# A change to a kernel

A Trainium2 kernel in raw Bass. Each change is traced through the code before it is run; then its result is given, and at the end why.

## The inputs

The reference program's inputs, by name, type and shape:

~~~text
x: float32 [3125, 256]
src: int32 [53125]
dst: int32 [53125]
edge_attr_10: float32 [53125, 10]
edge_attr_4: float32 [53125, 4]
L0_gnn_Wq: float32 [256, 256]
L0_gnn_bq: float32 [256]
L0_gnn_Wk: float32 [256, 256]
L0_gnn_bk: float32 [256]
L0_gnn_Wv: float32 [256, 256]
L0_gnn_bv: float32 [256]
L0_gnn_Ws: float32 [256, 256]
L0_gnn_bs: float32 [256]
L0_mix_Wqkv: float32 [1536, 256]
L0_mix_Wout: float32 [256, 512]
L0_mix_bout: float32 [256]
L0_ffn_gate_w: float32 [256, 8]
L0_ffn_gate_b: float32 [8]
L0_ffn_w1: float32 [8, 256, 1024]
L0_ffn_b1: float32 [8, 1024]
L0_ffn_w2: float32 [8, 1024, 256]
L0_ffn_b2: float32 [8, 256]
L1_gnn_w_00_0: float32 [64, 64]
L1_gnn_w_11_0: float32 [64, 64]
L1_gnn_w_01_1: float32 [64, 64]
L1_gnn_w_10_1: float32 [64, 64]
L1_gnn_fc_w1: float32 [10, 64]
L1_gnn_fc_w2: float32 [64, 1]
L1_mix_Wq: float32 [256, 256]
L1_mix_bq: float32 [256]
L1_mix_Wk: float32 [256, 256]
L1_mix_bk: float32 [256]
L1_mix_Wv: float32 [256, 256]
L1_mix_bv: float32 [256]
L1_mix_Wfc: float32 [256, 256]
L1_mix_bfc: float32 [256]
L1_ffn_W_gat: float32 [256, 16]
L1_ffn_att_src: float32 [4, 4]
L1_ffn_att_dst: float32 [4, 4]
L1_ffn_b_gat: float32 [16]
L1_ffn_ln_gamma: float32 [16]
L1_ffn_ln_beta: float32 [16]
L1_ffn_W1: float32 [4, 256, 512]
L1_ffn_b1: float32 [4, 512]
L1_ffn_W2: float32 [4, 512, 256]
L1_ffn_b2: float32 [4, 256]
L1_ffn_edge_index: int32 [2, 32768]
~~~

## The kernel

This version passes the check below. Parts that the changes do not touch are left out, as marked.

~~~python
import itertools
from contextlib import ExitStack
import concourse.bass as bass
from concourse import mybir
from concourse.bass import ds
F32 = mybir.dt.float32
I32 = mybir.dt.int32
BF = mybir.dt.bfloat16
ALU = mybir.AluOpType
ACT = mybir.ActivationFunctionType
AX = mybir.AxisListType
P = 128
# ... lines 13 to 38 left out
NE = 8
# ... lines 40 to 49 left out
    def link(self, ins):
        self.n += 1
        ins.then_inc(self.sem, 1)
        self.eng.wait_ge(self.sem, self.base + self.n)
# ... lines 54 to 61 left out
    def sb(self, name, shape, dt=F32):
        return self.stack.enter_context(self.nc.sbuf_tensor(name, shape, dt))
# ... lines 64 to 76 left out
def make_constants(nc, k):
    with Scope(nc) as s:
        made = s.sem("constants_made")
        with nc.Block(no_gpsimd_drain=True) as block:
            @block.gpsimd
            def _(pool):
                nc.gpsimd.memset(k.ident[:, :], 0.0).then_inc(made, 1)
                nc.gpsimd.memset(k.ones[:, :], 1.0).then_inc(made, 1)
                nc.gpsimd.memset(k.ones_h[:, :], 1.0).then_inc(made, 1)
                nc.gpsimd.memset(k.upper[:, :], 1.0).then_inc(made, 1)
                nc.gpsimd.iota(k.count_row[:, :], [[1, 512]], base=0, channel_multiplier=0,
                               allow_small_or_imprecise_dtypes=True).then_inc(made, 1)
                nc.gpsimd.iota(k.count_col[:, :], [[P, 4]], base=0, channel_multiplier=1,
                               allow_small_or_imprecise_dtypes=True).then_inc(made, 1)
                nc.gpsimd.iota(k.neg_col[:, :], [[1, 1]], base=0, channel_multiplier=-1,
                               allow_small_or_imprecise_dtypes=True).then_inc(made, 1)
                nc.gpsimd.iota(k.head_i[:, :], [[-1, H1]], base=H1, channel_multiplier=1).then_inc(made, 1)
                nc.gpsimd.memset(k.step_mask[:, :], 1.0).then_inc(made, 1)
                nc.gpsimd.memset(k.head_row[:, :], 0.0).then_inc(made, 1)
                nc.gpsimd.memset(k.armed_dummy[:, :], 0.0).then_inc(k.armed, 1)
                pool.wait_ge(made, 10)
                nc.gpsimd.affine_select(out=k.step_mask[:, :], in_=k.step_mask[:, :], compare_op=ALU.is_gt, fill=0.0,
                                        base=1, pattern=[[-H1, 2 * U]], channel_multiplier=1).then_inc(made, 1)
                nc.gpsimd.affine_select(out=k.head_row[:, :], in_=k.head_row[:, :], compare_op=ALU.not_equal, fill=1.0,
                                        base=0, pattern=[[0, 2 * U], [-1, H1]], channel_multiplier=1).then_inc(made, 1)
                pool.wait_ge(made, 12)
                nc.gpsimd.affine_select(out=k.step_mask[:, :], in_=k.step_mask[:, :], compare_op=ALU.is_gt, fill=0.0,
                                        base=H1, pattern=[[H1, 2 * U]], channel_multiplier=-1).then_inc(made, 1)
                nc.gpsimd.affine_select(out=k.ident[:, :], in_=k.ident[:, :], compare_op=ALU.not_equal, fill=1.0,
                                        base=0, pattern=[[-1, P]], channel_multiplier=1).then_inc(made, 1)
                nc.gpsimd.affine_select(out=k.upper[:, :], in_=k.upper[:, :], compare_op=ALU.is_gt, fill=0.0,
                                        base=0, pattern=[[1, P]], channel_multiplier=-1).then_inc(made, 1)
                nc.gpsimd.iota(k.node_id[:, :], [[P, NB]], base=0, channel_multiplier=1,
                               allow_small_or_imprecise_dtypes=True).then_inc(made, 1)
                pool.wait_ge(made, 16)
            @block.vector
            def _(dve):
                v = nc.vector
                dve.wait_ge(made, 16)
                v.tensor_scalar(k.head_i[:, :], k.head_i[:, :], H1 - 1, None, ALU.bitwise_and).then_inc(made, 1)
                dve.wait_ge(made, 17)
                v.tensor_copy(k.head_col[:, :], k.head_i[:, :]).then_inc(made, 1)
                dve.wait_ge(made, 18)
                v.tensor_scalar(k.head_col[:, :], k.head_col[:, :], 0.0, None, ALU.is_equal).then_inc(made, 1)
                v.tensor_scalar(k.node_mask[:, :], k.node_id[:, :], float(N), None, ALU.is_lt).then_inc(made, 1)
                v.tensor_copy(k.ident_h[:, :], k.ident[:, :]).then_inc(made, 1)
                dve.wait_ge(made, 21)
class Steps:
    def __init__(self, nc, s, k, name, pairs, chunks, groups, e):
# ... lines 126 to 138 left out
        self.rel_h = s.sb(name + "rel_h", [P, groups, P], BF)
        self.link = s.sb(name + "link", [P, 2, groups])
# ... lines 141 to 181 left out
    def widen(self, pe):
        pe.wait_ge(self.cmp_done, 1)
        self.nc.tensor.matmul(self.wide_end[:, 0:self.chunks], self.k.ones[0:1, :], self.end_step[:, :], start=True, stop=True).then_inc(self.spread, 1)
# ... lines 185 to 210 left out
    def cuts_begin(self, dve):
        v, k, c, groups, chunks = self.nc.vector, self.k, self.c, self.groups, self.chunks
        dve.wait_ge(self.spread, 1)
        c.link(v.tensor_tensor(self.below[:, :, :], wide(self.wide_end[:, 0:chunks].unsqueeze(1), [P, groups, chunks]),
                               wide(k.count_col[:, 0:groups].unsqueeze(2), [P, groups, chunks]), ALU.is_lt))
    def cuts_end(self, dve):
# ... lines 217 to 220 left out
        c.link(v.tensor_tensor(cut[:, 2], k.count_col[:, 0:groups], cut[:, 0], ALU.subtract))
# ... lines 222 to 224 left out
        c.link(v.scalar_tensor_tensor(out=cut[:, 5], in0=cut[:, 2], scalar=float(P), in1=cut[:, 4],
                                      op0=ALU.mult, op1=ALU.add))
# ... lines 227 to 246 left out
        c.link(v.scalar_tensor_tensor(out=flags[:, :, :], in0=tmp[:, :, :], scalar=RESET, in1=valid[:, :, :],
                                      op0=ALU.mult, op1=ALU.mult))
# ... lines 249 to 273 left out
def segment_softmax(nc, k, name, groups, heads, score, valid, starts, ends, scale, x1, xnT):
    J = groups * heads // 4
    with Scope(nc) as s:
# ... lines 277 to 292 left out
        with nc.Block(no_gpsimd_drain=True) as block:
# ... lines 294 to 326 left out
            def _(act):
# ... lines 328 to 330 left out
                nc.scalar.activation(x[:, :, :, :], x[:, :, :, :], ACT.Exp, scale=scale).then_inc(gone, 1)
# ... lines 332 to 500 left out
def normed_block(nc, k, act, b, slot, sem):
    nc.scalar.activation(slot, k.X[:, ds(b, 1), :].rearrange("p b d -> p (b d)"), ACT.Identity,
                         bias=k.shift[:, ds(b, 1)], scale=k.rstd[:, ds(b, 1)]).then_inc(sem, 1)
AT_COUNT, AT_CUTS, AT_MARK = 1, 5, 11
def project0(nc, k, pj, q_parts, kv_tab, pairs, e):
    PER = 5
    LASTT = NB // B5 - 1
    with Scope(nc) as s:
        xn = s.sb("p0_xn", [P, B5, D])
        bias = s.sb("p0_bias", [P, 3 * D])
# ... lines 511 to 518 left out
        part = s.sb("p0_part", [P, 3, D], BF)
# ... lines 520 to 533 left out
        with nc.Block(no_gpsimd_drain=True) as block:
            @block.scalar
            def _(act):
# ... lines 537 to 540 left out
                def turn(i, last=False):
                    for j in range(B5):
# ... lines 543 to 547 left out
                        nc.scalar.activation(kv[:, j, 0:K8, :], ps_m[:, 0:K8, :], ACT.Copy).then_inc(k_kept, 1)
# ... lines 549 to 575 left out
                    def link(n, ins):
                        ins.then_inc(split, 1)
                        pool.wait_ge(split, i * (5 * B5) + (n + 1))
# ... lines 579 to 590 left out
            def _(pe):
# ... lines 592 to 628 left out
                for ps, lo, n in ((ps_a, 0, 512), (ps_b, 512, 256)):
                    ins = nc.tensor.matmul(ps[:, 0:n], k.ones[0:1, :], pj.bias_qkv[:, lo:lo + n], start=True, stop=True)
# ... lines 631 to 644 left out
            def _(dve):
# ... lines 646 to 652 left out
                v.tensor_copy(bias[:, 0:512], ps_a[:, :]).then_inc(biased, 1)
                v.tensor_copy(bias[:, 512:768], ps_b[:, 0:D]).then_inc(biased, 1)
# ... lines 655 to 664 left out
                def turn(i, first=False, last=False):
                    c = Chain(dve, chain, i * (PER * B5))
                    for j in range(B5):
                        b = i * B5 + j
                        if not first:
# ... lines 670 to 672 left out
                        v.tensor_tensor(qkv[:, j, 0:512], ps_a[:, :], bias[:, 0:512], ALU.add)
                        v.tensor_tensor(qkv[:, j, 512:768], ps_b[:, 0:D], bias[:, 512:768], ALU.add).then_inc(ab_used, 1)
# ... lines 675 to 705 left out
                turn(0, first=True)
# ... lines 707 to 730 left out
                        ins = nc.tensor.matmul(ps[4 + c][:, 0:D], pj.mix_q[:, q, c * P:(c + 1) * P], t[:, q, :],
                                               start=(q == 0), stop=(q == 3))
                    ins.then_inc(ready, 1)
            @block.vector
            def _(dve):
                v = nc.vector
                for q in range(4):
                    dve.wait_ge(ready, q + 1)
                    v.tensor_copy(t[:, q, :], ps[q][:, 0:D]).then_inc(done, 1)
                for c in range(KC):
                    dve.wait_ge(ready, 5 + c)
                    v.tensor_tensor(k.Ws[:, c, :], k.Ws[:, c, :], ps[4 + c][:, 0:D], ALU.add).then_inc(done, 1)
                v.tensor_tensor(k.bias_s[:, 0:D], k.bias_s[:, 0:D], k.bias_s[:, D:2 * D], ALU.add).then_inc(done, 1)
                dve.wait_ge(done, 7)
def blocks_of(nc, engine, e, i):
    def loaded(row):
        return nc.values_load_multi_w_load_instructions(
            row, engines=(engine,), min_val=0, max_val=NB - 1,
            skip_runtime_bounds_check_because="build_steps clamps every block to 0..NB-1")[1]
    if e.step_row is None:
        return loaded(e.block_row[0:1, ds(i * U, U)])
    of = loaded(e.step_row[0:1, ds(i, 1), 0:U].rearrange("a b u -> a (b u)"))
    return [of[u % 2 * (U // 2) + u // 2] for u in range(U)]
Q4 = U // 2
B16 = 2 * U
RING = 8
AHEAD = 12
def attention(nc, k, e, q_parts, kv_tab, acc):
    HD = D // H1
    W = D + H1
    SCALE = float(HD ** -0.5)
    halves, duos = T1 // Q4, T1 // 2
    batches = -(-T1 // B16)
    NHOT, NEDGE, NROW = 4, 3, 4
# ... lines 765 to 771 stand in the diff
        nothing = s.sb("at_nothing", [P, W], BF)
        first_hot = s.sb("at_first_hot", [P, 2])
        score = s.sb("at_score", [P, 2, B16, H1])
        below = s.sb("at_below", [P, B16, H1])
        flags = s.sb("at_flags", [P, 2, 2, P])
        link = s.sb("at_link", [H1, 2, 2, B16])
        runs = s.sb("at_runs", [P, 2, P])
        corner = s.sb("at_corner", [P, 2, B16])
        ends = s.sb("at_ends", [H1, 2, 36])
        pick = s.sb("at_pick", [P, 2, B16])
        enter = s.sb("at_enter", [P, 2])
        fall = s.sb("at_fall", [H1, 2])
        fade = s.sb("at_fade", [H1, 2])
        fade_diag = s.sb("at_fade_diag", [H1, H1])
        shrink = s.sb("at_shrink", [P, H1])
        ps_q = [s.ps(f"at_q{h}", [P, 2, D]) for h in range(3)]
        ps_a = [s.ps(f"at_a{h}", [P, 2, 512]) for h in range(2)]
        ps_t = s.ps("at_t", [P, 512])
        by_row, by_max = ps_t[:, 0:P], ps_t[:, P:2 * P]
        corners, entering, fading = ps_t[0:H1, 256:256 + 2 * B16], ps_t[:, 320:356], ps_t[:, 384:384 + H1]
        fwd, bwd = runs[:, 0, :], runs[:, 1, :]
        got = [s.sem(f"at_got{h}") for h in range(RING)]
        rowed = [s.sem(f"at_rowed{h}") for h in range(NROW // 2)]
        flagged = [s.sem(f"at_flagged{h}") for h in range(2)]
        (cleared, away, hotted, built, firsted, asked, multiplied, reduced, scored, turned, chain, cornered, crossed, linked, spread, maxed,
         fell, faded, squared, spanned, rescaled, returned, diffed, exped, weighted, summed, added) = (
            s.sem("at_" + q) for q in (
                "cleared", "away", "hotted", "built", "firsted", "asked", "multiplied", "reduced", "scored", "turned", "chain", "cornered",
                "crossed", "linked", "spread", "maxed", "fell", "faded", "squared", "spanned", "rescaled", "returned", "diffed", "exped",
                "weighted", "summed", "added"))
        weighed = s.sem("at_weighed")
        def slot(hh):
            return slice(hh % RING * Q4, hh % RING * Q4 + Q4)
        def halves_of(j):
            return list(range(4 * j, min(4 * j + 4, halves))) if 0 <= j < batches else []
        with nc.Block(no_gpsimd_drain=True) as block:
            @block.gpsimd
            def _(pool):
                for t in range(T1):
                    if t >= RING * Q4:
                        pool.wait_ge(summed, t - RING * Q4 + 1)
                    if t >= AHEAD + 2:
                        pool.wait_ge(multiplied, (t - AHEAD) // 2)
                    nc.gpsimd.indirect_dma_start(
                        out=kv[:, t % (RING * Q4), 0:2 * D], out_offset=None, in_=kv_tab,
                        in_offset=bass.IndirectOffsetOnAxis(ap=e.src[:, t:t + 1], axis=0)).then_inc(got[t // Q4 % RING], 16)
            @block.sync
            def _(sp):
                def rows(d):
                    if 2 * d >= halves:
                        return
                    if d >= NROW // 2:
                        sp.wait_ge(hotted, 2 * d - NROW + 2)
                    h = d % (NROW // 2)
                    sp.dma_start(rel_row[:, 2 * h:2 * h + 2, :].rearrange("p h n -> p (h n)"),
                                 wide(e.rel_rows[d * U:(d + 1) * U, :].rearrange("t e -> (t e)").rearrange("(a n) -> a n", a=1),
                                      [P, U * P])).then_inc(rowed[h], 16)
                for d in range(2):
                    rows(d)
                for j in range(batches):
                    rows(2 * j + 2)
                    if j >= 2:
                        sp.wait_ge(maxed, j - 1)
                    sp.dma_start(flags[:, j % 2].rearrange("p x e -> p (x e)"),
                                 wide(e.flags_tab[j * B16:(j + 1) * B16].rearrange("t x e -> t (x e)").unsqueeze(1),
                                      [B16, H1, 2 * P])).then_inc(flagged[j % 2], 16)
                    sp.dma_start(link[:, j % 2], wide(e.link_tab[:, j * B16:(j + 1) * B16].unsqueeze(0), [H1, 2, B16]),
                                 allow_slow_non_contiguous=True).then_inc(flagged[j % 2], 16)
                    rows(2 * j + 3)
            @block.scalar
# ... lines 842 to 866 stand in the diff
                    if hh:
                        act.wait_ge(built, hh)
                    for u in range(Q4):
                        a(away_e[:, u, :], k.count_row[:, 0:P], ACT.Abs, bias=e.rel[:, hh * Q4 + u:hh * Q4 + u + 1], scale=-1.0).then_inc(away, 1)
                    made[0] += Q4
                    act.wait_ge(away, made[0])
                    if hh >= NEDGE:
                        act.wait_ge(summed, (hh - NEDGE + 1) * Q4)
                    a(hot_e[:, hh % NEDGE], away_e[:, :, :], ACT.Relu, bias=k.ones[:, 0:1], scale=-1.0).then_inc(built, 1)
                def weigh(j, us):
                    hh = 4 * j + 2
                    if hh >= halves:
                        return
                    act.wait_ge(exped, hh + 1)
                    for u in us:
                        for h in range(H1):
# ... lines 883 to 893 stand in the diff
                        a(fade[:, j % 2:j % 2 + 1], fall[:, j % 2:j % 2 + 1], ACT.Exp, scale=SCALE).then_inc(faded, 1)
                    act.wait_ge(diffed, j + 1)
# ... lines 896 to 912 stand in the diff
                def fetch(dd):
                    if dd >= duos:
                        return
                    i = dd // Q4
                    if dd % Q4 == 0:
                        where[i] = nc.values_load_multi_w_load_instructions(
                            e.step_row[0:1, i, :], engines=(mybir.EngineType.PE,), min_val=0, max_val=NB - 1,
                            skip_runtime_bounds_check_because="build_steps clamps every block to 0..NB-1")[1]
                    pe.wait_ge(hotted, dd // 2 + 1)
                    if dd >= 3:
                        pe.wait_ge(multiplied, dd - 2)
                    for u in range(2):
                        t = 2 * dd + u
                        b = where[i][Q4 * u + dd % Q4]
                        for n in range(3):
                            ins = nc.tensor.matmul(ps_q[dd % 3][:, u, :], hot_n[:, t // Q4 % NHOT, t % Q4 * P:(t % Q4 + 1) * P],
                                                   q_parts[:, ds(b, 1), n, :].rearrange("p a d -> p (a d)"), start=(n == 0), stop=(n == 2))
                    ins.then_inc(asked, 1)
                def attend(j, *xs):
                    for x in xs:
                        p = j * U + x
                        if j < 0 or p >= duos:
                            continue
                        if p >= 2:
                            pe.wait_ge(added, p - 1)
                        nc.tensor.matmul(ps_a[p % 2][:, 1, 0:W], nothing[:, 0:P], nothing[:, :], start=True, stop=False, skip_group_check=True)
                        pe.wait_ge(built, p // 2 + 1)
                        if p // 2 % 4 == 2:
                            pe.wait_ge(weighed, Q4 * (p // 8 + 1))
                        else:
                            pe.wait_ge(weighted, p // 8 * 3 + (0, 1, 0, 2)[p // 2 % 4] + 1)
                        for u in range(2):
                            t = 2 * p + u
                            if u == 0:
                                to = ps_a[p % 2][:, 0, 0:W]
                            else:
                                r = nc.s_assert_within(where[p // Q4][U + p % Q4], 0, 1,
                                                       skip_runtime_bounds_check_because="a step's block is its neighbour's or the next one")
                                to = ps_a[p % 2][:, ds(r, 1), 0:W].rearrange("p a w -> p (a w)")
                            nc.tensor.matmul(to, hot_e[:, t // Q4 % NEDGE, t % Q4, :], kv[:, t % (RING * Q4), D:2 * D + H1],
                                             start=(u == 0), stop=(u == 1), skip_group_check=True).then_inc(summed, 1)
                        if p % Q4 == Q4 - 1:
                            del where[p // Q4]
                for x in range(4):
                    fetch(x)
                for j in range(batches + 1):
# ... lines 959 to 961 left out
                    attend(i, 0)
                    fetch(at + 6)
                    attend(i, 1, 2, 3)
                    fetch(at + 7)
                    attend(i, 4, 5)
                    fetch(at + 8)
                    attend(i, 6, 7)
                    fetch(at + 9)
                    fetch(at + 10)
                    if j < batches:
                        pe.wait_ge(scored, j + 1)
                        pe.wait_ge(diffed, j)
                        nc.tensor.transpose(by_row, score[:, j % 2].rearrange("p t h -> p (t h)"), k.ident[:, :]).then_inc(turned, 1)
                    if j < batches:
                        pe.wait_ge(cornered, j + 1)
                        if j >= 2:
                            pe.wait_ge(rescaled, j - 1)
                        nc.tensor.matmul(corners, k.head_col[:, :], corner[:, :, :].rearrange("p a t -> p (a t)"),
                                         start=True, stop=True).then_inc(crossed, 1)
                        pe.wait_ge(linked, j + 1)
                        nc.tensor.matmul(entering, k.head_row[:, :], ends[:, j % 2, :], start=True, stop=True).then_inc(spread, 1)
                        fetch(at + 11)
                        pe.wait_ge(maxed, j + 1)
                        nc.tensor.transpose(by_max, bwd, k.ident[:, :]).then_inc(returned, 1)
                        if j:
                            pe.wait_ge(squared, j)
                            nc.tensor.matmul(fading, k.ones[0:H1, :], fade_diag[:, :], start=True, stop=True).then_inc(spanned, 1)
            @block.vector
            def _(dve):
                v = nc.vector
                c = Chain(dve, chain)
                base = {}
                def load(i):
                    if 0 <= i < T1 // U:
# ... lines 996 to 1001 stand in the diff
                    hh, o = dd // 2, slot(dd // 2).start + dd % 2 * 2
                    dve.wait_ge(got[hh % RING], 16 * Q4 * (hh // RING + 1))
# ... lines 1004 to 1009 stand in the diff
                    hh = S[x]
                    dve.wait_ge(multiplied, 2 * hh + 2)
                    v.tensor_reduce(score[:, hh // 4 % 2, x * Q4:(x + 1) * Q4, :],
                                    kv[:, slot(hh), 0:D].rearrange("p u (h d) -> p u h d", d=HD), AX.X, ALU.add).then_inc(reduced, 1)
                def weight(A, x):
                    if x >= len(A):
                        return
                    hh = A[x]
                    dve.wait_ge(exped, hh + 1)
                    rows = kv[:, slot(hh), D:2 * D].rearrange("p u (h d) -> p u h d", d=HD)
                    v.tensor_tensor(rows, rows, wide(kv[:, slot(hh), 2 * D:2 * D + H1].unsqueeze(3), [P, Q4, H1, HD]),
                                    ALU.mult).then_inc(weighted, 1)
                def add(j, x):
                    p = j * U + x
                    if j < 0 or p >= duos:
                        return
                    dve.wait_ge(summed, 2 * p + 2)
                    if p:
                        dve.wait_ge(added, p)
                    to = acc[:, ds(base[p // Q4][p % Q4], 2), :]
                    v.tensor_tensor(to, to, ps_a[p % 2][:, :, 0:W], ALU.add).then_inc(added, 1)
                def rescale(j):
                    if j < 1 or j >= batches:
                        return
                    b = base[2 * j][0]
                    dve.wait_ge(spanned, j)
                    dve.wait_ge(firsted, j)
                    dve.wait_ge(added, j * U)
                    c.link(v.tensor_scalar(shrink[:, :], fading, first_hot[:, j % 2:j % 2 + 1], None, ALU.mult))
                    wide_row = acc[:, ds(b, 1), 0:D].rearrange("p a (h d) -> p (a h) d", d=HD)
                    row = acc[:, ds(b, 1), D:W].rearrange("p a h -> p (a h)")
                    v.scalar_tensor_tensor(out=row, in0=shrink[:, :], scalar=1.0, in1=row, op0=ALU.add, op1=ALU.mult).then_inc(cleared, 1)
                    v.scalar_tensor_tensor(out=wide_row, in0=wide(shrink[:, :].unsqueeze(2), [P, H1, HD]), scalar=1.0, in1=wide_row,
                                           op0=ALU.add, op1=ALU.mult).then_inc(rescaled, 1)
                v.memset(acc[:, :, :], 0.0).then_inc(cleared, 1)
                v.memset(score[:, :, :, :], 0.0).then_inc(cleared, 1)
# ... lines 1046 to 1051 stand in the diff
                for j in range(batches + 1):
                    S, A, i, at = halves_of(j), halves_of(j - 1), j - 1, U * j
                    last = j == batches
                    h, x = j % 2, score[:, j % 2]
                    load(2 * i)
                    multiply(at + 3)
                    rescale(i)
                    weight(A, 0)
                    reduce(S, 0)
                    weight(A, 1)
                    if 1 <= i < batches:
                        dve.wait_ge(rescaled, i)
                        dve.wait_ge(cleared, 4 + 2 * i)
                    add(i, 0)
                    reduce(S, 1)
                    add(i, 1)
                    load(2 * i + 1)
                    add(i, 2)
                    multiply(at + 4)
                    add(i, 3)
                    multiply(at + 5)
                    weight(A, 3)
                    add(i, 4)
                    reduce(S, 2)
                    add(i, 5)
                    multiply(at + 6)
                    multiply(at + 7)
                    if not last and j:
                        v.tensor_copy(ends[:, h, 0:1], ends[:, 1 - h, B16:B16 + 1]).then_inc(cleared, 1)
                    reduce(S, 3)
                    if not last:
                        dve.wait_ge(reduced, S[-1] + 1)
                        v.tensor_tensor(x, x, wide(e.hole[:, j * B16:(j + 1) * B16].unsqueeze(2), [P, B16, H1]), ALU.add).then_inc(scored, 1)
                    add(i, 6)
                    add(i, 7)
# ... lines 1087 to 1119 left out
def combine0(nc, k, acc, stats):
    with Scope(nc) as s:
        xn = s.sb("c0_xn", [P, B5, D])
        bias = s.sb("c0_bias", [P, D])
# ... lines 1124 to 1130 left out
        with nc.Block(no_gpsimd_drain=True) as block:
# ... lines 1132 to 1138 left out
            def _(pool):
                pool.wait_ge(ready, 1)
                for b in range(NB):
                    pool.wait_ge(normed, b + 1)
                    xb = k.X[:, b, :]
                    nc.gpsimd.tensor_tensor(xb, xb, bias[:, :], ALU.add).then_inc(biased, 1)
            @block.tensor
            def _(pe):
# ... lines 1147 to 1161 left out
                nc.tensor.matmul(ps_o[0][:, 0:D], k.ones[0:1, :], k.bias_s[:, 0:D], start=True, stop=True).then_inc(spread, 1)
# ... lines 1163 to 1169 left out
            def _(dve):
                v = nc.vector
                dve.wait_ge(spread, 1)
                v.tensor_copy(bias[:, :], ps_o[0][:, 0:D]).then_inc(ready, 1)
# ... lines 1174 to 1200 left out
class Experts0:
    def __init__(self, nc, s, a):
        FC = FE // P
        self.nc, self.a = nc, a
        self.space = s.sb("x0_space", [P, 28, U, P], BF)
# ... lines 1206 to 1220 left out
def experts0(nc, k, a, x0, buf, out_buf, pairs, pair, place_i):
# ... lines 1222 to 1224 left out
    with Scope(nc) as s:
# ... lines 1226 to 1238 left out
        with nc.Block(no_gpsimd_drain=True) as block:
# ... lines 1240 to 1301 left out
            def _(act):
                act.sem_inc(h_kept, 2)
                for i in range(0, NE // 2):
                    for j in range(2):
                        e = i * 2 + j
                        for f in range(FC):
                            act.wait_ge(h_done, e * FC + (f + 1))
                            nc.scalar.activation(hid[:, f, :], ps_h[f % 2][:, 0:CAP], ACT.Relu, bias=b1[:, j, f:f + 1]).then_inc(h_kept, 1)
# ... lines 1310 to 1315 left out
            def _(dve):
# ... lines 1317 to 1323 left out
                def turn(i, first=False, last=False):
                    for j in range(2):
# ... lines 1326 to 1328 left out
                        if not first:
# ... lines 1330 to 1334 left out
                turn(0, first=True)
# ... lines 1336 to 1338 left out
def return0(nc, k, out_buf, slot_i, factor, ef, angular, stats, pairs, pair, place_i, x0):
    with Scope(nc) as s:
# ... lines 1341 to 1349 left out
        with nc.Block(no_gpsimd_drain=True) as block:
# ... lines 1351 to 1376 left out
            def _(dve):
# ... lines 1378 to 1383 left out
                for g in range(NB // B5):
                    yg, zg = y[:, g * B5:(g + 1) * B5, :], z[:, g * B5:(g + 1) * B5, :]
                    xg = k.X[:, g * B5:(g + 1) * B5, :]
                    S = [P, B5, D]
                    dve.wait_ge(got[g], 16 * B5)
                    c.link(v.tensor_tensor(yg, yg, wide(factor[:, g * B5:(g + 1) * B5].unsqueeze(2), S), ALU.mult))
                    v.tensor_tensor(m[:, 0], yg, yg, ALU.is_equal)
# ... lines 1391 to 1403 left out
def sort_and_route(nc, k, edge_index, pairs, pair, place_i, buf, slot_i, factor, ef, x0):
# ... lines 1405 to 1409 left out
    with Scope(nc) as s:
        work = ef.h[:, :, :].rearrange("p a q -> p (a q)").bitcast(BF)
        assert 2 * ef.h.shape[1] * ef.h.shape[2] == 4 * U * P
        early = [x[:, :, :].rearrange("p a q -> p (a q)").bitcast(BF).rearrange("p (i u d) -> p i u d", u=U, d=P)
# ... lines 1414 to 1420 left out
        digit = s.sb("so_digit", [P, 2, C2], BF)
        count_h = s.sb("so_count_h", [P, P], BF)
# ... lines 1423 to 1426 left out
        hi = s.sb("so_hi", [P, C2, NH], BF)
# ... lines 1428 to 1435 left out
        part = s.sb("so_part", [P, 2, U, 2, NH], BF)
# ... lines 1437 to 1444 left out
        S = [P, NB, NE]
# ... lines 1446 to 1449 left out
        bias = s.sb("r0_bias", [P, NE])
# ... lines 1451 to 1466 left out
        asked, exped, chosen, ranked, routed, zeroed, emptied, ready = (
            s.sem("r0_" + q) for q in ("asked", "exped", "chosen", "ranked", "routed", "zeroed", "emptied", "ready"))
# ... lines 1469 to 1472 left out
        with nc.Block(no_gpsimd_drain=True) as block:
            @block.sync
            def _(sp):
# ... lines 1476 to 1493 left out
                for load, first in ((x0.load1, 2 * LENT), (x0.load2, 2 * LENT + 2 * per)):
                    for e in range(2):
                        sp.wait_ge(turned, 2 * (first + (e + 1) * per))
# ... lines 1497 to 1527 left out
            def _(pe):
# ... lines 1529 to 1542 left out
                nc.tensor.matmul(ps_g[0][:, 0:NE], k.ones[0:1, :], k.gate_b[:, :], start=True, stop=True).then_inc(spread, 1)
# ... lines 1544 to 1562 left out
                nc.tensor.matmul(ps_all, k.ones[:, :], rhs, start=True, stop=True).then_inc(ranked, 1)
# ... lines 1564 to 1597 left out
                nc.tensor.matmul(ps_b[:, 1, :], k.ones[:, :], tot[:, 0], start=True, stop=True).then_inc(summed, 1)
# ... lines 1599 to 1612 left out
            def _(act):
                for i in range(turns):
# ... lines 1615 to 1618 left out
                    if 1 <= i <= NB:
# ... lines 1620 to 1622 left out
                        nc.scalar.activation(xT[:, (i - 1) % 2], ps_t[(i - 1) % 2][:, 0:KC, :], ACT.Copy).then_inc(kept_x, 1)
                    act.wait_ge(counted, i + 1)
                    nc.scalar.activation(upto[:, i * U:(i + 1) * U, :].rearrange("p u n -> p (u n)"), ps_c[i % 2], ACT.Copy).then_inc(kept, 1)
                act.wait_ge(asked, 1)
# ... lines 1627 to 1637 left out
                def lower(i):
                    h = i % 2
                    for q in range(2):
# ... lines 1641 to 1643 left out
                        nc.scalar.activation(lo_t[:, h, q * (U // 2):(q + 1) * (U // 2), :], ps_t[q][:, :, :], ACT.Copy).then_inc(lowered, 1)
                def round_start(i):
# ... lines 1646 to 1649 left out
                    nc.scalar.activation(part[:, h, :, 0, :], start[:, h], ACT.Copy).then_inc(rounded, 1)
# ... lines 1651 to 1657 left out
            def _(dve):
# ... lines 1659 to 1679 left out
                v.tensor_copy(bias[:, :], ps_g[0][:, 0:NE]).then_inc(spread, 1)
                dve.wait_ge(spread, 2)
                for i in range(turns):
                    if i % HP == 0:
                        v.tensor_tensor(hi[:, i * U:(i + HP) * U, :], wide(count_h[:, 0:NH].unsqueeze(1), [P, HP * U, NH]),
                                        wide(digit[:, 1, i * U:(i + HP) * U].unsqueeze(2), [P, HP * U, NH]), ALU.is_equal).then_inc(high, 1)
                    v.tensor_tensor(lo(i), wide(count_h[:, :].unsqueeze(1), [P, U, P]),
                                    wide(digit[:, 0, i * U:(i + 1) * U].unsqueeze(2), [P, U, P]), ALU.is_equal).then_inc(hot, 1)
                    if 3 <= i < NB + 3:
                        dve.wait_ge(done, i - 2)
                        v.tensor_tensor(logits[:, i - 3, :], ps_g[(i - 3) % 2][:, 0:NE], bias[:, :], ALU.add).then_inc(taken, 1)
                c.link(v.tensor_tensor(not_before[:, :], wide(k.count_col[:, 0:1], [P, P]), k.count_row[:, 0:P], ALU.is_ge))
# ... lines 1692 to 1694 left out
                v.tensor_tensor(rt[:, 0], logits[:, :, :], wide(rr[:, 0].unsqueeze(2), S), ALU.subtract).then_inc(asked, 1)
# ... lines 1696 to 1703 left out
                v.tensor_tensor(rt[:, 3], rt[:, 2], wide(rr[:, 4].unsqueeze(2), S), ALU.is_equal).then_inc(chosen, 1)
                dve.wait_ge(ranked, 1)
                whole = ps_all.rearrange("p (b e) -> p b e", e=NE)
                for x in range(NE):
                    ins = v.tensor_tensor_scan(rt[:, 4, :, x], wide(k.ones[:, 0:1], [P, NB]), whole[:, :, x], 0.0, ALU.mult, ALU.add)
# ... lines 1709 to 1734 left out
                c.link(v.tensor_tensor_scan(tot[:, 1], wide(k.ones[:, 0:1], [P, NH]), ps_b[:, 1, :], 1.0, ALU.mult, ALU.add))
# ... lines 1736 to 1778 left out
class Scatter:
    FILLED = CG + NB
    def __init__(self, s, name, first, last):
        self.first, self.turns = first, last - first
        assert self.turns % 2 == 0
        self.sent = [s.sem(name + f"sent{h}") for h in range(2)]
    def columns(self, i):
        return range((self.first + i) * U, min((self.first + i + 1) * U, self.FILLED))
# ... lines 1787 to 1801 left out
class EdgeRadial:
# ... lines 1803 to 1806 left out
    def __init__(self, nc, s, a, attr, emb, e, scale):
        Q, W2, T = self.Q, self.W2, self.TILES
        assert C1 * P % self.LD == 0 and T * 32 == P and 10 * W2 <= 32
        self.nc, self.a, self.e, self.scale, self.emb_loads = nc, a, e, scale, emb
# ... lines 1811 to 1835 left out
    def load(self, sp, first, last):
        for x in range(first, last):
# ... lines 1838 to 1867 left out
    def activate(self, act, ps_h, ps_r, hs):
        T = self.TILES
        SILU_NORM = 1.679177
        def take(x):
# ... lines 1872 to 1874 left out
            self.nc.scalar.activation(self.rad[:, x % 2, :], ps_r[x % 2][:, :], ACT.Copy,
                                      scale=float(SILU_NORM / 8.0 * self.scale)).then_inc(self.taken, 1)
        for x in range(self.LOADS):
            if x >= 2:
                act.wait_ge(self.radial, x - 1)
            for t in range(T):
                n = T * x + t
                act.wait_ge(self.hid, n + 1)
                self.nc.scalar.activation(hs[x % 2][:, t, :], ps_h[n % self.HB][:, :], ACT.Silu, scale=float(10.0 ** -0.5)).then_inc(self.acted, 1)
# ... lines 1884 to 1892 left out
def gram1(nc, k, x_tab, sums, e, ef, angular, factor, acc, pairs, pair, place_i):
    with Scope(nc) as s:
# ... lines 1895 to 1902 left out
        by_step, made, faced, copied, emptied = (s.sem("ef_" + q) for q in ("by_step", "made", "faced", "copied", "emptied"))
# ... lines 1904 to 1907 left out
        with nc.Block(no_gpsimd_drain=True) as block:
# ... lines 1909 to 1931 left out
            def _(pe):
# ... lines 1933 to 1936 left out
                for i in range(0, NB // B5):
# ... lines 1938 to 1943 left out
                    if i < G1:
                        pe.wait_ge(made, i + 1)
# ... lines 1946 to 1955 left out
            def _(dve):
# ... lines 1957 to 1967 left out
                def make(g):
                    dve.wait_ge(by_step, 16 * G1)
                    v.tensor_tensor(rows[:, g], angular[:, g].rearrange("p e m -> p m e"),
                                    wide(radial_by_step[:, g].unsqueeze(1), [P, 4, P]), ALU.mult).then_inc(made, 1)
# ... lines 1972 to 1991 left out
def mixer_matrix1(nc, k, sums, G, g_bias, pairs, pair, place_i):
    HD = 32
    with Scope(nc) as s:
# ... lines 1995 to 2005 left out
        with nc.Block(no_gpsimd_drain=True) as block:
# ... lines 2007 to 2010 left out
            def _(pe):
# ... lines 2012 to 2037 left out
                nc.tensor.matmul(ps[2][0:1, 0:D], k.ones[0:1, 0:1], bfc, start=False, stop=True).then_inc(ready, 1)
# ... lines 2039 to 2062 left out
def convolve(nc, k, e, x_tab, factor, acc):
# ... lines 2064 to 2066 left out
    with Scope(nc) as s:
# ... lines 2068 to 2079 left out
        with nc.Block(no_gpsimd_drain=True) as block:
# ... lines 2081 to 2102 left out
            def _(act):
                for i in range(turns):
                    h = i % 2
                    act.wait_ge(got[i % RT], 16 * U * (i // RT + 1))
                    for u in range(U):
# ... lines 2108 to 2110 left out
                        nc.scalar.activation(msg[:, h, u, 0:D], xg[:, i % RT, u, :], ACT.Copy, scale=factor[:, t:t + 1, 0])
                        for m in range(3):
                            ins = nc.scalar.activation(msg[:, h, u, D + m * M:D + (m + 1) * M], xg[:, i % RT, u, 0:M], ACT.Copy,
                                                       scale=factor[:, t:t + 1, 1 + m])
                        ins.then_inc(scaled, 1)
            @block.vector
            def _(dve):
                v = nc.vector
                S = [P, U, 3, M]
                def mark(i):
                    if i >= turns:
                        return
                    v.tensor_tensor(hot[:, i % 2], wide(counted.unsqueeze(1), [P, U, P]),
                                    wide(e.rel[:, i * U:(i + 1) * U].unsqueeze(2), [P, U, P]), ALU.is_equal)
# ... lines 2125 to 2165 left out
def combine1(nc, k, a, acc, G, g_bias, e2, pairs2, stats):
    M = 64
    with Scope(nc) as s:
        xn = s.sb("c1_xn", [P, B5, D])
        bias = s.sb("c1_bias", [P, D])
# ... lines 2171 to 2181 left out
        with nc.Block(no_gpsimd_drain=True) as block:
# ... lines 2183 to 2191 left out
            def _(act):
                for i in range(0, NB // B5):
                    for j in range(B5):
                        b = i * B5 + j
                        act.wait_ge(turned, b + 1)
                        nc.scalar.activation(ac[:, j, :], acc[:, ds(b, 1), :].rearrange("p a w -> p (a w)"), ACT.Copy)
                        normed_block(nc, k, act, b, xn[:, j, :], normed)
            @block.gpsimd
            def _(pool):
                pool.wait_ge(ready, 1)
                for b in range(NB):
                    pool.wait_ge(normed, b + 1)
                    xb = k.X[:, b, :]
                    nc.gpsimd.tensor_tensor(xb, xb, bias[:, :], ALU.add).then_inc(biased, 1)
# ... lines 2206 to 2208 left out
            def _(pe):
# ... lines 2210 to 2229 left out
                nc.tensor.matmul(ps_o[0][:, 0:D], k.ones[0:1, :], g_bias[:, :], start=True, stop=True).then_inc(spread, 1)
# ... lines 2231 to 2242 left out
            def _(dve):
# ... lines 2244 to 2258 left out
                v.tensor_copy(bias[:, :], ps_o[0][:, 0:D]).then_inc(ready, 1)
# ... lines 2260 to 2291 left out
def gate_rows(nc, k, h_tab, d_parts, xnT, row_cols, x1):
    with Scope(nc) as s:
# ... lines 2294 to 2305 left out
        with nc.Block(no_gpsimd_drain=True) as block:
# ... lines 2307 to 2322 left out
            def _(pe):
                nc.tensor.matmul(ps_c[:, :], k.ones[0:1, :], k.gat_rows[:, :], start=True, stop=True).then_inc(spread, 1)
# ... lines 2325 to 2345 left out
            def _(dve):
# ... lines 2347 to 2355 left out
                def turn(i, first=False, last=False):
                    c = Chain(dve, chain, i * (PER * B5) + 1)
                    for j in range(B5):
# ... lines 2359 to 2361 left out
                        if not first:
# ... lines 2363 to 2372 left out
                turn(0, first=True)
# ... lines 2374 to 2402 left out
class ExpertPass:
# ... lines 2404 to 2436 left out
    def activate(self, act, n, e):
# ... lines 2438 to 2440 left out
        for f in range(FX // P):
            ins = self.nc.scalar.activation(self.hid[:, e % 2, f, :], self.ps_h[e % 2][:, f * P:(f + 1) * P], ACT.Gelu,
                                            bias=self.x1.b1[:, e, f:f + 1])
# ... lines 2444 to 2447 left out
def gate_scores(nc, k, e, h_tab, d_parts, rows, score, x1, xnT, y_tab):
    turns = T2 // U
    RT = 4
    with Scope(nc) as s:
        hg = s.sb("gs_h", [P, RT, U, GW])
        rel_row = s.sb("gs_rel_row", [1, 2, U * P], BF)
        hot = s.sb("gs_hot", [P, 2, U * P], BF)
# ... lines 2455 to 2461 left out
        freed, spread, hotted, asked, chain, took = (
            s.sem("gs_" + q) for q in ("freed", "spread", "hotted", "asked", "chain", "took"))
# ... lines 2464 to 2468 left out
        with nc.Block(no_gpsimd_drain=True) as block:
# ... lines 2470 to 2497 left out
            def _(sp):
                for i in range(turns):
                    if i >= 2:
                        sp.wait_ge(spread, i - 1)
                    sp.dma_start(rel_row[:, i % 2, :], e.rel_rows[i * U:(i + 1) * U, :].rearrange("t e -> (t e)").rearrange("(a n) -> a n", a=1)).then_inc(
                        row[i % 2], 16)
            @block.tensor
            def _(pe):
                pe.wait_ge(x1.got, x1.loads)
                def spread_row(i):
# ... lines 2508 to 2510 left out
                    if i:
                        pe.wait_ge(hotted, i)
                    for n in range(0, U * P, 512):
                        ins = nc.tensor.matmul(ps_b[:, n:n + 512], k.ones_h[:, :], rel_row[:, i % 2, n:n + 512], start=True, stop=True)
                    ins.then_inc(spread, 1)
                def fetch(i):
                    if i >= turns:
                        return
                    pe.wait_ge(hotted, i + 1)
# ... lines 2520 to 2524 left out
                    ins.then_inc(asked, 1)
# ... lines 2526 to 2532 left out
            def _(dve):
                v = nc.vector
                def mark(i):
# ... lines 2536 to 2538 left out
                    if i >= 2:
                        dve.wait_ge(asked, i - 1)
                    v.tensor_scalar(hot[:, i % 2, :], ps_b[:, :], k.count_col[:, 0:1], None, ALU.is_equal).then_inc(hotted, 1)
                def add(i):
# ... lines 2543 to 2546 left out
                    dve.wait_ge(asked, i + 1)
# ... lines 2548 to 2575 left out
def gate_sums(nc, k, e, rows, weight, acc, x1, xnT):
# ... lines 2577 to 2587 left out
    with Scope(nc) as s:
        part = s.sb("gu_part", [P, 2, CS, 3, W], BF)
        hot = s.sb("gu_hot", [P, 4, U, P], BF)
        zero = s.sb("gu_zero", [P, 512], BF)
# ... lines 2592 to 2597 left out
        with nc.Block(no_gpsimd_drain=True) as block:
# ... lines 2599 to 2622 left out
            def _(act):
                def slice_off(c, n):
# ... lines 2625 to 2627 left out
                    nc.scalar.activation(part[:, c % 2, :, n, 0:16], rows[:, c * CS:(c + 1) * CS, :], ACT.Copy)
                    nc.scalar.activation(part[:, c % 2, :, n, 16:W], weight[:, c * CS:(c + 1) * CS, :], ACT.Copy).then_inc(cut, 1)
# ... lines 2630 to 2637 left out
            def _(dve):
# ... lines 2639 to 2650 left out
                def build(i):
# ... lines 2652 to 2655 left out
                    v.tensor_tensor(hot[:, i % 4], wide(k.count_row[:, 0:P].unsqueeze(1), [P, U, P]),
                                    wide(e.rel[:, i * U:(i + 1) * U].unsqueeze(2), [P, U, P]), ALU.is_equal).then_inc(built, 1)
# ... lines 2658 to 2684 left out
def top_two(nc, k, acc, row_cols, gates, y, back, y_tab):
    with Scope(nc) as s:
# ... lines 2687 to 2691 left out
        with nc.Block(no_gpsimd_drain=True) as block:
# ... lines 2693 to 2703 left out
            def _(dve):
# ... lines 2705 to 2727 left out
                def first_best(score, best, hot, tmp):
# ... lines 2729 to 2732 left out
                    c.link(v.tensor_tensor(hot, tmp, wide(r[:, 8].unsqueeze(2), S4), ALU.is_equal))
# ... lines 2734 to 2744 left out
def experts1(nc, k, x1, y, back, y_tab, gates, out):
# ... lines 2746 to 2749 left out
    with Scope(nc) as s:
# ... lines 2751 to 2755 left out
        with nc.Block(no_gpsimd_drain=True) as block:
# ... lines 2757 to 2767 left out
            def _(act):
                for q, x in enumerate(by_pe):
                    if q >= DR:
                        act.wait_ge(mixed, q - DR + 1)
                    for e in range(NX):
                        ins = nc.scalar.activation(diag[:, q % DR, e, :], k.ident[:, :], ACT.Copy, scale=gates[:, order[x], e:e + 1])
# ... lines 2774 to 2802 left out
class Kept:
    def __init__(self, s):
        self.ident = s.sb("ident", [P, P])
        self.ident_h = s.sb("ident_h", [P, P], BF)
        self.ones = s.sb("ones", [P, P])
        self.ones_h = s.sb("ones_h", [1, P], BF)
        self.upper = s.sb("upper", [P, P])
        self.count_row = s.sb("count_row", [P, 512])
        self.count_col = s.sb("count_col", [P, 4])
        self.neg_col = s.sb("neg_col", [P, 1])
# ... lines 2813 to 2840 left out
class Graph:
    def __init__(self, s, name, groups, streamed=False, over=None, kept=None):
# ... lines 2843 to 2848 left out
            self.link_tab = s.nc.dram_tensor(name + "link", [2, groups * P], F32, kind="Internal").ap()
# ... lines 2850 to 2857 left out
        self.rel_rows = s.nc.dram_tensor(name + "rel_rows", [groups * P, P], BF, kind="Internal").ap()
        self.chunk = s.sb(name + "chunk", [P, groups], I32)
def program(nc, a, out):
    with Scope(nc) as s:
# ... lines 2862 to 2871 left out
        with Scope(nc) as g:
            e1 = Graph(g, "e1_", G1, streamed=True)
            with Scope(nc) as t:
                q_parts = t.sb("q_parts", [P, NB, 3, D], BF)
# ... lines 2876 to 2925 left out
            with Scope(nc) as t:
                acc = t.sb("acc2", [P, NB, 16 + H2])
                with Scope(nc) as t2:
                    rows = t2.sb("gate_edge_rows", [P, G2 * P, 16])
                    score = t2.sb("score2", [P, G2 * P, H2])
                    with Scope(nc) as t3:
                        d_parts = t3.sb("d_parts", [P, NB, 3, H2], BF)
# ... lines 2933 to 2974 left out
~~~

## The check

Each version is built for the chip and then run in the instruction-level simulator with its race detector on. The run must end, and the outputs must be finite and agree with the reference within bounds. A version can fail by a data race, a semaphore race, a deadlock, NaN or inf, wrong values, a read of memory that it has not written, or a refusal by the build. The simulator fills memory that was never written with NaN and refuses most reads of bytes that still belong to an earlier tile.

## Change 1, to the kernel above

~~~diff
--- before.py
+++ after.py
@@ -765,7 +765,6 @@
     with Scope(nc) as s:
         kv = s.sb("at_kv", [P, RING * Q4, 2 * D + H1])
         rel_row = s.sb("at_rel_row", [P, NROW, Q4 * P], BF)
-        away_n = s.sb("at_away_n", [P, Q4 * P], BF)
         away_e = s.sb("at_away_e", [P, Q4, P])
         hot_n = s.sb("at_hot_n", [P, NHOT, Q4 * P], BF)
         hot_e = s.sb("at_hot_e", [P, NEDGE, Q4, P])
@@ -842,25 +841,6 @@
             def _(act):
                 a = nc.scalar.activation
                 made = [0]
-                def node_hot(hh):
-                    if hh >= halves:
-                        return
-                    act.wait_ge(rowed[hh // 2 % (NROW // 2)], 16 * (hh // NROW + 1))
-                    if hh:
-                        act.wait_ge(hotted, hh)
-                    if hh >= NHOT:
-                        act.wait_ge(asked, 2 * (hh - NHOT) + 2)
-                    a(away_n[:, :], rel_row[:, hh % NROW, :], ACT.Abs, bias=k.neg_col[:, :]).then_inc(away, 1)
-                    made[0] += 1
-                    act.wait_ge(away, made[0])
-                    a(hot_n[:, hh % NHOT, :], away_n[:, :], ACT.Relu, bias=k.ones[:, 0:1], scale=-1.0).then_inc(hotted, 1)
-                def first(j):
-                    if j >= batches:
-                        return
-                    act.wait_ge(hotted, 4 * j + 1)
-                    if j >= 3:
-                        act.wait_ge(rescaled, j - 2)
-                    a(first_hot[:, j % 2:j % 2 + 1], hot_n[:, 4 * j % NHOT, 0:1], ACT.Copy).then_inc(firsted, 1)
                 def edge_hot(hh):
                     if hh >= halves:
                         return
@@ -883,11 +863,7 @@
                             row = kv[:, hh % RING * Q4 + u, D + h * HD:D + (h + 1) * HD]
                             ins = a(row, row, ACT.Copy, scale=kv[:, hh % RING * Q4 + u, 2 * D + h:2 * D + h + 1])
                         ins.then_inc(weighed, 1)
-                for x in range(4):
-                    node_hot(x)
                 edge_hot(0)
-                for x in range(4, 8):
-                    node_hot(x)
                 for j in range(batches):
                     if j:
                         act.wait_ge(fell, j)
@@ -896,17 +872,12 @@
                     for x, hh in enumerate(halves_of(j)):
                         act.wait_ge(got[hh % RING], 16 * Q4 * (hh // RING + 1))
                         a(kv[:, slot(hh), 2 * D:W + D], below[:, x * Q4:(x + 1) * Q4, :], ACT.Exp, scale=SCALE).then_inc(exped, 1)
-                    first(j + 1)
                     edge_hot(4 * j + 1)
                     weigh(j, (0, 1))
-                    node_hot(4 * j + 8)
                     weigh(j, (2, 3))
                     edge_hot(4 * j + 2)
-                    node_hot(4 * j + 9)
                     edge_hot(4 * j + 3)
-                    node_hot(4 * j + 10)
                     edge_hot(4 * j + 4)
-                    node_hot(4 * j + 11)
             @block.tensor
             def _(pe):
                 where = {}
@@ -996,6 +967,20 @@
                         base[i] = nc.values_load_multi_w_load_instructions(
                             e.step_row[0:1, i, 0:Q4], engines=(mybir.EngineType.DVE,), min_val=0, max_val=NB - 1,
                             skip_runtime_bounds_check_because="build_steps clamps every block to 0..NB-1")[1]
+                def node_hot(hh):
+                    if hh >= halves:
+                        return
+                    dve.wait_ge(rowed[hh // 2 % (NROW // 2)], 16 * (hh // NROW + 1))
+                    if hh >= NHOT:
+                        dve.wait_ge(asked, 2 * (hh - NHOT) + 2)
+                    if hh and hh % 4 == 0:
+                        j = hh // 4
+                        if j >= 3:
+                            dve.wait_ge(rescaled, j - 2)
+                        v.tensor_scalar(first_hot[:, j % 2:j % 2 + 1], rel_row[:, hh % NROW, 0:1], k.count_col[:, 0:1], None,
+                                        ALU.is_equal).then_inc(firsted, 1)
+                    v.tensor_scalar(hot_n[:, hh % NHOT, :], rel_row[:, hh % NROW, :], k.count_col[:, 0:1], None,
+                                    ALU.is_equal).then_inc(hotted, 1)
                 def multiply(dd):
                     if dd >= duos:
                         return
@@ -1004,6 +989,8 @@
                     dve.wait_ge(asked, dd + 1)
                     rows = kv[:, o:o + 2, 0:D]
                     v.tensor_tensor(rows, rows, ps_q[dd % 3][:, :, :], ALU.mult).then_inc(multiplied, 1)
+                    if dd % 2 == 1:
+                        node_hot(hh + NHOT)
                 def reduce(S, x):
                     if x >= len(S):
                         return
@@ -1046,6 +1033,8 @@
                 v.memset(ends[:, :, :], LOW).then_inc(cleared, 1)
                 v.memset(nothing[:, :], 0.0).then_inc(cleared, 1)
                 dve.wait_ge(cleared, 4)
+                for hh in range(NHOT):
+                    node_hot(hh)
                 multiply(0)
                 multiply(1)
                 multiply(2)
~~~

### Trace

1. The diff, hunk by hunk.
 - Hunk 1 removes the SBUF buffer `away_n`.
 - Hunk 2 removes `node_hot` and `first` from the scalar engine. They waited on `rowed`, `hotted`, `asked`, `away` and `rescaled`, and incremented `away`, `hotted` and `firsted`.
 - Hunks 3 and 4 remove their calls: eight `node_hot` calls before the loop, `first(j + 1)` and four `node_hot` per batch.
 - Hunk 5 defines `node_hot` on the vector engine. It writes `first_hot` (now inside it, when `hh % 4 == 0`) and `hot_n` by `is_equal` against `k.count_col`.
 - Hunk 6 calls `node_hot(hh + NHOT)` after `multiply(dd)` for odd `dd`.
 - Hunk 7 calls `node_hot(0..3)` before `multiply(0)`.

2. Removed names and counts. `away_n` was used only inside the removed `node_hot`. `made[0]` is now raised only by `edge_hot`, with `made[0] += Q4` matching four `then_inc(away, 1)`, so `act.wait_ge(away, made[0])` still counts correctly. `hotted` and `firsted` now have the vector engine as their only printed source. This closes.

3. Operand legality. `tensor_scalar` reads bf16 `rel_row` and one fp32 `[P, 1]` scalar `k.count_col[:, 0:1]`, all in SBUF. The Trainium skill says of VectorE that a `[P, 1]` operand is read at its own dtype and converted. The iota with `channel_multiplier=1` puts p in column 0, so `is_equal` gives 1 where rel equals p. For integers, relu(1 - |rel - p|) gives the same value. `first_hot` formerly copied column 0 of `hot_n`; it now compares column 0 of `rel_row`, the same number. `count_col` is written by `make_constants`. Values close.

4. `rel_row` reuse. Could `rows(d)` overwrite rows still being read? It waits `hotted >= 2*d - 2`. Duo d = 2 overwrites rows 0 and 1, read for hh 0 and 1, and needs `hotted` 2. At hh = 4, `first_hot` also reads row 0, but that read stands before the `hot_n` instruction that raises `hotted`, on the same engine. ScalarE/VectorE/GpSimdE queues are strict FIFO by the skill's PSUM page. The separate unsemaphored-pair warning concerns a read after a write on VectorE, and neither of these two reads what the other writes. No fault found here.

5. `hot_n` reuse. For hh >= 4 the wait is `asked >= 2*(hh - 4) + 2`. The call comes from `multiply(dd)` with hh - 4 = dd // 2 and dd odd, so it asks for `asked >= dd + 1`, exactly what `multiply` already waited on. It closes at once for hh = 4 (dd = 1, asked 2) and hh = 12 (dd = 17, asked 18).

6. Supply to PE. `fetch(dd)` waits `hotted >= dd // 2 + 1`. For dd = 8 that is 5, given by hh = 4, issued after `multiply(1)`. `fetch(8)` also needs `multiplied >= 6`, so the one-hot is produced earlier than the other wait is met. The same gap holds later: fetch 2*hh depends on `multiply(2*hh - 7)`.

7. Supply from DMA. hh = 4 waits `rowed[0] >= 32`, from `rows(2)`, which needs `hotted >= 2`; `node_hot(0)` and `node_hot(1)` give that. hh = 6 waits `rowed[1] >= 32`, from `rows(3)`, needing `hotted >= 4`, given by the initial four. hh = 12 waits `rowed[0] >= 64`, from `rows(6)`, needing `hotted >= 10`; hh = 9 comes from `multiply(11)`. None of these waits is circular.

8. `first_hot` and `rescaled`. The new lines are `j = hh // 4`, `if j >= 3: dve.wait_ge(rescaled, j - 2)`. `rescaled` is raised in `rescale(j)` on the vector engine itself, the same queue. So the question is whether `rescale(j - 2)` stands earlier in that queue than `node_hot(4*j)`.
 For j = 1: hh = 4, called from `multiply(1)`, no wait. For j = 2: hh = 8, called from `multiply(9)`, no wait. For j = 3: hh = 12, so dd // 2 = 8, dd = 17, and the wait is `rescaled >= 1`.

9. Where `multiply(17)` stands. `multiply(0..2)` precede the loop. Trip j prints `multiply(at + 3)` to `multiply(at + 7)`, at = 8*j: trip 0 gives 3 to 7, trip 1 gives 11 to 15, trip 2 begins with 19. Duos 8 to 10 and 16 to 18 are not printed; the loop's tail falls in the left-out lines 1087 to 1119. Its position can be bounded. `multiply(19)` waits `asked >= 20`, so `fetch(19)` must have run, and that waits `multiplied >= 17`. Before trip 2 the printed calls give only 3 + 5 + 5 = 13. At least four more must therefore stand in the tails of trips 0 and 1. With the duos in order, these are 8, 9, 10 at the end of trip 0 and 16, 17, 18 at the end of trip 1, so `multiply(17)` precedes `multiply(19)`.

10. Where `rescale(1)` stands. The printed call is `rescale(i)` with i = j - 1, placed after `multiply(at + 3)`. In trip 0 i = -1 and in trip 1 i = 0; both return by `if j < 1`. Trip 2 gives `rescale(1)`, after `multiply(19)`. It is the first increment of `rescaled`.
 So the vector queue reads: `multiply(17)`, `node_hot(12)` waiting `rescaled >= 1`, `multiply(18)`, then trip 2 with `multiply(19)` and `rescale(1)`. The wait stands ahead of its only supplier on the same in-order engine.

11. Could another engine raise it? `rescaled` is only waited on by PE (`pe.wait_ge(rescaled, j - 1)`); no other printed line increments it. In the version before the change, `first(3)` waited on the scalar engine in its trip 2, so the vector engine was free to go on to `rescale(1)`. Moving the block to the vector engine also moved it a trip earlier than its supplier. In general `node_hot(4*j)` comes in trip j - 2 and needs `rescale(j - 2)`, which comes in trip j - 1.

12. Does hh = 12 exist? It needs halves > 12, that is T1 of at least 52. T1's definition is left out, but a ring of 32 steps, guards such as `j >= 3`, and tables sized in groups of 128 steps all point to far more. With fewer than four batches the wait would never be issued.

13. Weighing. Space, operands, values, `rel_row`, `hot_n` and `rowed` close. The one fault is the vector engine waiting for `rescaled >= 1` before it reaches its own `rescale(1)`. It holds on every schedule. With the vector engine stopped, `multiplied` and `added` stop, and PE, SP and the scalar engine then run out of work behind it. The forecast is a hang in `attention`, at the first-row flag of batch 3.

Verdict before the run: it deadlocks (chance of passing: 4 in 100).

### Result

The version deadlocked.

~~~text
DeadlockException: Deadlock detected!
simulate(): machine quiescent with 19 timeline(s) still parked — deadlock:
  Core 0: DVE waits for an instruction of its own.
  Core 0: DVE is stuck at I-20906 (TensorScalarPtr, kernel.py:980): at_rescaled (Sem183) i
~~~

## Trying a fix

Steps 8 to 10 found it: DVE stops at kernel.py:980 on `at_rescaled`; the line is cut after "i". The repair needs a third `first_hot` column, whose previous reader, `rescale(j - 3)`, precedes `node_hot(4*j)`; bare removal of the wait would overwrite a live flag.

~~~diff
--- before.py
+++ after.py
@@ -770,5 +770,5 @@
         hot_e = s.sb("at_hot_e", [P, NEDGE, Q4, P])
         nothing = s.sb("at_nothing", [P, W], BF)
-        first_hot = s.sb("at_first_hot", [P, 2])
+        first_hot = s.sb("at_first_hot", [P, 3])
         score = s.sb("at_score", [P, 2, B16, H1])
         below = s.sb("at_below", [P, B16, H1])
@@ -976,7 +976,7 @@
                     if hh and hh % 4 == 0:
                         j = hh // 4
-                        if j >= 3:
-                            dve.wait_ge(rescaled, j - 2)
-                        v.tensor_scalar(first_hot[:, j % 2:j % 2 + 1], rel_row[:, hh % NROW, 0:1], k.count_col[:, 0:1], None,
+                        if j >= 4:
+                            dve.wait_ge(rescaled, j - 3)
+                        v.tensor_scalar(first_hot[:, j % 3:j % 3 + 1], rel_row[:, hh % NROW, 0:1], k.count_col[:, 0:1], None,
                                         ALU.is_equal).then_inc(firsted, 1)
                     v.tensor_scalar(hot_n[:, hh % NHOT, :], rel_row[:, hh % NROW, :], k.count_col[:, 0:1], None,
@@ -1023,5 +1023,5 @@
                     dve.wait_ge(firsted, j)
                     dve.wait_ge(added, j * U)
-                    c.link(v.tensor_scalar(shrink[:, :], fading, first_hot[:, j % 2:j % 2 + 1], None, ALU.mult))
+                    c.link(v.tensor_scalar(shrink[:, :], fading, first_hot[:, j % 3:j % 3 + 1], None, ALU.mult))
                     wide_row = acc[:, ds(b, 1), 0:D].rearrange("p a (h d) -> p (a h) d", d=HD)
                     row = acc[:, ds(b, 1), D:W].rearrange("p a h -> p (a h)")
~~~

`node_hot(4*j)` likely stands in the tail of trip j - 2, while `rescale(j - 3)` stands near that trip's start, so the wait is met in queue order. Writer and reader both index by `j % 3`. The extra column costs 4 bytes per partition, against the larger `away_n` already removed. The remaining risk is a left-out reader of `first_hot` or a race that the early stop hid; both look small. Chance of passing: 88 in 100.

The patched version passed the check.

The run shows no deadlock, race or wrong value in the patched version, for these inputs and within the check's bounds (not run on a chip). The patch cures the fault: `rescaled >= j - 3` still guards the column's previous reader. That `multiply(8*j - 7)` stands in trip j - 2 rests on left-out lines, read through step 9's bound. It gives up only 4 bytes per partition. A third column is not the only repair: another, not tried, is to set the flag from `hot_n` after `rescale(j - 2)` in trip j - 1.

## Why change 1 failed

The rule comes from the code: an engine cannot get past a wait whose only increment stands later in its own program. The Trainium skill's PSUM page adds that VectorE's queue is strict FIFO. In the passing kernel the wait stood in `first` on the scalar engine, so the vector engine could go on to `rescale(1)`. A chip would hang as well (not run).

The trace in hindsight. Steps 8 to 10 decided it, and the cause was the right one.

Step 11 is false in "`rescaled` is only waited on by PE": the vector engine waits too, by `dve.wait_ge(rescaled, i)` before `add(i, 0)` and by the new wait in `node_hot`. The conclusion that no other engine raises it stands.

Step 9 placed duos 16 to 18 in left-out lines by a bound (at least 17 - 13 = 4 missing calls) together with the order of the duos; the bound alone reaches only duo 16. The stuck `at_rescaled` wait bears the placing of duo 17 out. Step 12 guessed that T1 reaches 52; the message settles that a `rescaled` wait was issued.

To carry over. When a block with a reuse wait moves to the engine that itself raises that semaphore, find in that engine's program order where the awaited increment stands; if it comes after the wait, either move the block behind the increment or give the buffer more slots, with the wait's target set back to match.
